# A change to a kernel

A Trainium2 kernel in Tile. Each change is traced through the code before it is run; then its result is given, and at the end why.

## The inputs

The reference program's inputs, by name, type and shape:

~~~text
x: float32 [128, 128, 256]
adj: int32 [128, 128, 128]
L0_gnn_weight: float32 [3, 256, 256]
L0_gnn_w_ih: float32 [768, 256]
L0_gnn_w_hh: float32 [768, 256]
L0_gnn_b_ih: float32 [768]
L0_gnn_b_hh: float32 [768]
L1_gnn_W: float32 [256, 256]
L1_gnn_a: float32 [1, 512]
~~~

## The kernel

This version passes the check below. Lines that stand in the diff are not repeated here, as marked.

~~~python
from contextlib import ExitStack
import concourse.bass as bass
import concourse.tile as tile
from concourse import mybir
from concourse.masks import make_identity
from concourse._compat import with_exitstack
F32 = mybir.dt.float32
I32 = mybir.dt.int32
AF = mybir.ActivationFunctionType
ALU = mybir.AluOpType
AX = mybir.AxisListType
P = 128
D = 256
C = D // P
G = 4
T = G * P
H = T // 2
NL = 3
EPS = 1e-5
ALPHA = 0.2
BIG = 1e30
@with_exitstack
def preln_gnn_kernel(
    ctx: ExitStack,
    tc: tile.TileContext,
    x: bass.AP,
    adj: bass.AP,
    weight_t: bass.AP,
    w_ih_t: bass.AP,
    w_hh_t: bass.AP,
    b_ih: bass.AP,
    b_hh: bass.AP,
    gat_w: bass.AP,
    gat_w_t: bass.AP,
    gat_a: bass.AP,
    out: bass.AP,
):
    nc = tc.nc
    B = x.shape[0]
    NG = B // G
    const = ctx.enter_context(tc.tile_pool(name="const", bufs=1))
# ... lines 42 to 47 stand in the diff
    def load(g):
        xt = io.tile([P, G, D], F32, tag="xt", name=f"xt_{g}")
        nc.sync.dma_start(xt, x[g * G : (g + 1) * G].rearrange("b t d -> t b d"))
        at = io.tile([P, G, P], I32, tag="at", name=f"at_{g}", bufs=2)
        nc.sync.dma_start(at, adj[g * G : (g + 1) * G].rearrange("b s t -> s b t"))
        return xt, at
    loaded = {0: load(0)}
    setup = ExitStack()
    once = setup.enter_context(tc.tile_pool(name="once", bufs=1))
    ident = const.tile([P, P], F32, name="ident")
    make_identity(nc, ident)
    mhalf = const.tile([P, G], F32, name="mhalf")
    nc.gpsimd.memset(mhalf, -0.5)
    wih = once.tile([P, C, 3 * D], F32, name="wih")
    nc.sync.dma_start(wih, w_ih_t.rearrange("(c p) o -> p c o", p=P))
    wt = once.tile([P, NL, C, D], F32, name="wt")
    nc.sync.dma_start(
        wt.rearrange("p l c d -> p (l c) d"),
        weight_t.rearrange("l (c p) d -> p (l c) d", p=P),
    )
    whh = once.tile([P, C, 3 * D], F32, name="whh")
    nc.sync.dma_start(whh, w_hh_t.rearrange("(c p) o -> p c o", p=P))
    bih = const.tile([P, 3 * C], F32, name="bih")
    nc.sync.dma_start(bih, b_ih)
    bhh = const.tile([P, 3 * C], F32, name="bhh")
    nc.sync.dma_start(bhh, b_hh)
    gw = once.tile([P, C, D], F32, name="gw")
    nc.sync.dma_start(gw, gat_w.rearrange("(c p) f -> p c f", p=P))
    gwt = const.tile([P, C, D], F32, name="gwt")
    nc.sync.dma_start(gwt, gat_w_t.rearrange("(c p) o -> p c o", p=P))
    ga = const.tile([P, 2 * C], F32, name="ga")
    nc.sync.dma_start(ga, gat_a)
    brz = const.tile([P, 2 * C], F32, name="brz")
    nc.vector.tensor_add(brz, bih[:, 0 : 2 * C], bhh[:, 0 : 2 * C])
    nc.vector.tensor_scalar_mul(brz, brz, 0.5)
    bhn = const.tile([P, C], F32, name="bhn")
    nc.vector.tensor_scalar_mul(bhn, bhh[:, 2 * C : 3 * C], 0.5)
    wf = once.tile([P, NL, C, 3 * D], F32, name="wf")
    for l in range(NL):
        for c in range(C):
            for n in range(2):
# ... lines 89 to 100 stand in the diff
    def stationary_sums(w, name):
        s = const.tile([P, 3, 7, P], F32, name=f"s_{name}")
        v = w.rearrange("p k (g o m) -> p k g o m", g=3, o=2)
        eng = nc.gpsimd
        w11, w21 = v[:, 0, :, 0, :], v[:, 0, :, 1, :]
        w12, w22 = v[:, 1, :, 0, :], v[:, 1, :, 1, :]
        eng.tensor_tensor(s[:, :, S1, :], w21, w22, ALU.add)
        eng.tensor_tensor(s[:, :, S2, :], s[:, :, S1, :], w11, ALU.subtract)
        eng.tensor_tensor(s[:, :, S3, :], w11, w21, ALU.subtract)
        eng.tensor_tensor(s[:, :, S4, :], w12, s[:, :, S2, :], ALU.subtract)
        eng.tensor_scalar(s[:, :, N22, :], w22, -1.0, None, ALU.mult)
        nc.scalar.copy(s[:, :, W11, :], w11)
        nc.scalar.copy(s[:, :, W12, :], w12)
        return s
    s_hh = stationary_sums(whh, "hh")
    s_f = [stationary_sums(wf[:, l], f"f{l}") for l in range(NL)]
    zero = once.tile([P, T], F32, name="zero")
    nc.vector.memset(zero, 0.0)
    c1 = ps_sum.tile([P, 2, T], F32, name="c1")
    c2 = ps_sum.tile([P, 2, H], F32, name="c2")
# ... lines 121 to 127 stand in the diff
    for i in range(2):
        pa = gate_bank(f"pa_{i}")
# ... lines 130 to 453 stand in the diff
    import concourse.bacc as bacc
    from concourse.bass_utils import run_bass_kernel_spmd
    def laid(a):
        return np.ascontiguousarray(a)
    arrays = {
        "in_x": laid(x),
        "in_adj": laid(adj),
        "in_weight_t": laid(np.asarray(L0_gnn_weight).transpose(0, 2, 1)),
        "in_w_ih_t": laid(np.asarray(L0_gnn_w_ih).T),
        "in_w_hh_t": laid(np.asarray(L0_gnn_w_hh).T),
        "in_b_ih": laid(np.asarray(L0_gnn_b_ih).reshape(-1, P).T),
        "in_b_hh": laid(np.asarray(L0_gnn_b_hh).reshape(-1, P).T),
        "in_gat_w": laid(L1_gnn_W),
        "in_gat_w_t": laid(np.asarray(L1_gnn_W).T),
        "in_gat_a": laid(np.asarray(L1_gnn_a).reshape(-1, P).T),
    }
    nc = bacc.Bacc("TRN2", target_bir_lowering=False, num_devices=1)
    args = [
        nc.dram_tensor(name, a.shape, mybir.dt.from_np(a.dtype), kind="ExternalInput").ap()
        for name, a in arrays.items()
    ]
    args.append(nc.dram_tensor("out_0", _OUT, F32, kind="ExternalOutput").ap())
    with tile.TileContext(nc) as tc:
        preln_gnn_kernel(tc, *args)
    r = run_bass_kernel_spmd(nc, [arrays], core_ids=[0])
    return r.results[0]["out_0"]
~~~

## The check

Each version is built for the chip and then run in the instruction-level simulator with its race detector on. The run must end, and the outputs must be finite and agree with the reference within bounds. A version can fail by a data race, a semaphore race, a deadlock, NaN or inf, wrong values, a read of memory that it has not written, or a refusal by the build. The simulator fills memory that was never written with NaN and refuses most reads of bytes that still belong to an earlier tile. Tile gives a tile its slot at its first write; tiles of one tag take their slots in the order in which the code first writes them, while other ready work may be reordered; a deadlock over slots is found when the kernel is built. The race detector takes semaphore waits and drains, with what follows from them, as order. Queue order serves between TensorE's matmuls and transposes, except in the row-tile case below; on another engine it does not order a compute instruction's write after an earlier compute instruction's read, whatever the distance. It also counts as data races, when nothing orders them, two engines on one PSUM bank and 32-partition quadrant, reads included; two matmuls from different row tiles of one tiling mode into one bank and quadrant; and two Pool instructions in which different Q7 cores both read or both write the same 16 partitions, the cores being counted from each operand's start partition. A wait on an engine's compute instruction covers its earlier compute instructions. Most reads of SBUF or PSUM bytes last written under another tensor's name are refused, padding included.

## Change 1, to the kernel above

~~~diff
--- before.py
+++ after.py
@@ -42,6 +42,9 @@
     io = ctx.enter_context(tc.tile_pool(name="io", bufs=6))
     ps_sum = ctx.enter_context(tc.tile_pool(name="ps_sum", bufs=1, space=bass.MemoryType.PSUM))
     ps_misc = ctx.enter_context(tc.tile_pool(name="ps_misc", bufs=3, space=bass.MemoryType.PSUM))
+    def on_pe(instruction):
+        tc.keep_in_program_order(instruction)
+    put = on_pe
     def misc_bank(name):
         return ps_misc.tile([P, T], F32, tag="misc", name=name)
     gate_bank = misc_bank
@@ -89,12 +92,14 @@
                 cols = slice(n * 3 * P, (n + 1) * 3 * P)
                 pw = gate_bank(f"pw_{l}_{c}_{n}")
                 for k in range(C):
-                    nc.tensor.matmul(
-                        pw[:, 0 : 3 * P],
-                        wt[:, l, k, c * P : (c + 1) * P],
-                        wih[:, k, cols],
-                        start=(k == 0),
-                        stop=(k == C - 1),
+                    on_pe(
+                        nc.tensor.matmul(
+                            pw[:, 0 : 3 * P],
+                            wt[:, l, k, c * P : (c + 1) * P],
+                            wih[:, k, cols],
+                            start=(k == 0),
+                            stop=(k == C - 1),
+                        )
                     )
                 nc.vector.tensor_copy(wf[:, l, c, cols], pw[:, 0 : 3 * P])
     S1, S2, S3, S4, N22, W11, W12 = range(7)
@@ -121,7 +126,7 @@
     u = ps_sum.tile([P, 2, H], F32, name="u")
     m7 = ps_sum.tile([P, 2, H], F32, name="m7")
     for bank in (c1[:, 0, :], c1[:, 1, :], c2.rearrange("p g t -> p (g t)")):
-        nc.tensor.matmul(bank, ident, zero, start=True, stop=True)
+        on_pe(nc.tensor.matmul(bank, ident, zero, start=True, stop=True))
     ab = once.tile([P, 2, C, P], F32, name="ab")
     nc.gpsimd.memset(ab, 1.0)
     wa = const.tile([P, 2, D], F32, name="wa")
@@ -130,324 +135,485 @@
         for k in range(C):
             col = i * C + k
             nc.vector.tensor_scalar_mul(ab[:, i, k, :], ab[:, i, k, :], ga[:, col : col + 1])
-            nc.tensor.matmul(
-                pa[:, 0:D], ab[:, i, k, :], gw[:, k, :], start=(k == 0), stop=(k == C - 1)
+            on_pe(
+                nc.tensor.matmul(
+                    pa[:, 0:D], ab[:, i, k, :], gw[:, k, :], start=(k == 0), stop=(k == C - 1)
+                )
             )
         nc.vector.tensor_copy(wa[:, i, :], pa[:, 0:D])
     setup.close()
     work = ctx.enter_context(tc.tile_pool(name="work", bufs=2))
     gate = ctx.enter_context(tc.tile_pool(name="gate", bufs=2))
     small = ctx.enter_context(tc.tile_pool(name="small", bufs=4))
-    def norm_scales(src, name):
+    PE, ACT, DVE, DVE2, POOL = "PE", "ACT", "DVE", "DVE2", "POOL"
+    HOP = 0.15
+    class Order:
+        def __init__(self):
+            self.free = dict.fromkeys((PE, ACT, DVE, POOL, "port"), 0.0)
+            self.tasks = []
+        def begin(self, engine, ready):
+            start = max(self.free[DVE if engine == DVE2 else engine], ready + HOP)
+            if engine in (DVE2, POOL):
+                start = max(start, self.free["port"])
+            return start
+        def take(self, engine, length, ready):
+            done = self.begin(engine, ready) + length
+            self.free[DVE if engine == DVE2 else engine] = done
+            if engine in (DVE2, POOL):
+                self.free["port"] = done
+            return done
+        def add(self, rank, generator):
+            task = [rank, generator, next(generator, None)]
+            if task[2] is not None:
+                self.tasks.append(task)
+                self.tasks.sort(key=lambda t: t[0])
+            return task
+        def issue(self, task):
+            done = self.take(*task[2])
+            try:
+                task[2] = task[1].send(done)
+            except StopIteration:
+                task[2] = None
+                self.tasks.remove(task)
+            return done
+        def fill(self, until, close=()):
+            while True:
+                best = None
+                for task in self.tasks:
+                    engine, length, ready = task[2]
+                    if engine == PE:
+                        continue
+                    start = self.begin(engine, ready)
+                    late = start + length > until + 0.1 if engine[:3] in close else start >= until
+                    if not late and (best is None or start < best[0] - 0.05):
+                        best = start, task
+                if best is None:
+                    return
+                self.issue(best[1])
+        def matmuls(self, most):
+            end = self.free[PE] + most
+            while True:
+                for task in self.tasks:
+                    engine, length, ready = task[2]
+                    if engine == PE and ready + HOP <= self.free[PE] + 0.05 and self.free[PE] < end:
+                        self.issue(task)
+                        break
+                else:
+                    return
+        def finish(self, tasks):
+            tasks = [t for t in tasks if t[2] is not None]
+            while tasks:
+                best = None
+                for task in self.tasks:
+                    start = self.begin(task[2][0], task[2][2])
+                    if best is None or start < best[0] - 0.05:
+                        best = start, task
+                self.issue(best[1])
+                tasks = [t for t in tasks if t[2] is not None]
+    order = Order()
+    def norm_scales(src, ready, name):
         st = small.tile([P, G, 6], F32, tag="st", name=f"st_{name}")
         mv = small.tile([P, G, 2], F32, tag="mv", name=f"mv_{name}")
         for k in range(G):
-            nc.vector.bn_stats(st[:, k, :], src[:, k, :])
-            nc.vector.bn_aggr(mv[:, k, :], st[:, k, :])
+            t = yield DVE, 0.31, ready
+            put(nc.vector.bn_stats(st[:, k, :], src[:, k, :]))
+            t = yield DVE, 0.1, t - HOP
+            put(nc.vector.bn_aggr(mv[:, k, :], st[:, k, :]))
+        t = yield DVE, 0.08, t - HOP
         ve = small.tile([P, G], F32, tag="ve", name=f"ve_{name}")
-        nc.vector.tensor_scalar_add(ve, mv[:, :, 1], EPS)
+        put(nc.vector.tensor_scalar_add(ve, mv[:, :, 1], EPS))
+        t = yield POOL, 1.05, t
         rstd = small.tile([P, G], F32, tag="rstd", name=f"rstd_{name}")
-        nc.gpsimd.tensor_tensor(rstd, ve, mhalf, ALU.pow)
+        put(nc.gpsimd.tensor_tensor(rstd, ve, mhalf, ALU.pow))
+        t = yield POOL, 0.2, t - HOP
         nm = small.tile([P, G], F32, tag="nmean", name=f"nmean_{name}")
-        nc.gpsimd.tensor_scalar(nm, mv[:, :, 0], -1.0, None, ALU.mult)
+        put(nc.gpsimd.tensor_scalar(nm, mv[:, :, 0], -1.0, None, ALU.mult))
+        t = yield POOL, 0.2, t - HOP
         nb = small.tile([P, G], F32, tag="nb", name=f"nb_{name}")
-        nc.gpsimd.tensor_tensor(nb, nm, rstd, ALU.mult)
-        return rstd, nb
-    def norm_apply(src, rstd, nb, name):
-        h = work.tile([P, G, D], F32, tag="h", name=f"h_{name}", bufs=5)
+        put(nc.gpsimd.tensor_tensor(nb, nm, rstd, ALU.mult))
+        return rstd, nb, t
+    def norm_apply(src, rstd, nb, ready, name):
+        h = None
         for k in range(G):
-            nc.scalar.activation(
+            t = yield ACT, 0.5, ready
+            if h is None:
+                h = work.tile([P, G, D], F32, tag="h", name=f"h_{name}", bufs=5)
+            put(nc.scalar.activation(
                 h[:, k, :], src[:, k, :], AF.Relu, bias=nb[:, k : k + 1], scale=rstd[:, k : k + 1]
-            )
-        return h
+            ))
+        return h, t
     def columns_tile(tag, name):
         return work.tile(
             [P, C, T], F32, tag=tag, name=f"{tag}_{name}", bufs=6 if tag == "hT" else 2
         )
     T1, D1, T2, T4, T3 = range(5)
-    def moving_sums(X, name, eng):
+    def moving_sums(X, ready, name, eng, engine, scale):
+        yield engine, 0.36 * scale, ready
         t = work.tile([P, 5, H], F32, tag=f"t{name[0]}", name=f"t_{name}")
-        eng.tensor_tensor(t[:, T3, :], X[:, 1, H:T], X[:, 0, H:T], ALU.subtract)
-        eng.tensor_tensor(t[:, T1 : D1 + 1, :], X[:, :, H:T], X[:, :, 0:H], ALU.subtract)
-        eng.tensor_tensor(t[:, T2, :], X[:, 1, H:T], t[:, T1, :], ALU.subtract)
-        eng.tensor_tensor(t[:, T4, :], t[:, D1, :], t[:, T1, :], ALU.subtract)
-        return t
-    def to_columns(h, name):
-        hT = columns_tile("hT", name)
+        put(eng.tensor_tensor(t[:, T3, :], X[:, 1, H:T], X[:, 0, H:T], ALU.subtract))
+        yield engine, 0.62 * scale, ready
+        put(eng.tensor_tensor(t[:, T1 : D1 + 1, :], X[:, :, H:T], X[:, :, 0:H], ALU.subtract))
+        yield engine, 0.36 * scale, ready
+        put(eng.tensor_tensor(t[:, T2, :], X[:, 1, H:T], t[:, T1, :], ALU.subtract))
+        done = yield engine, 0.36 * scale, ready
+        put(eng.tensor_tensor(t[:, T4, :], t[:, D1, :], t[:, T1, :], ALU.subtract))
+        return t, done
+    def to_columns(h, ready, name):
+        hT = None
         for c in range(C):
+            t = yield PE, 0.44, ready
+            if hT is None:
+                hT = columns_tile("hT", name)
             pt = misc_bank(f"pt_{name}_{c}")
             for k in range(G):
-                nc.tensor.transpose(
+                put(nc.tensor.transpose(
                     pt[:, k * P : (k + 1) * P], h[:, k, c * P : (c + 1) * P], ident
-                )
-            if c == 0:
-                nc.scalar.copy(hT[:, c, :], pt)
-            else:
-                nc.vector.tensor_copy(hT[:, c, :], pt)
-        return hT
-    def to_rows(hT, name):
+                ))
+            t = yield ACT, 0.57, t
+            put(nc.scalar.copy(hT[:, c, :], pt))
+        return hT, t
+    def to_rows(hT, ready, name):
         for half in range(G // 2):
+            t = yield PE, 0.44, ready
             pt = misc_bank(f"pr_{name}_{half}").rearrange("p (k d) -> p k d", d=D)
             for k in range(2):
                 for c in range(C):
-                    t = half * 2 + k
-                    nc.tensor.transpose(
-                        pt[:, k, c * P : (c + 1) * P], hT[:, c, t * P : (t + 1) * P], ident
-                    )
-            yield half, pt
-    def aggregate(h, hT, A, name):
-        aT = columns_tile("aT", name)
+                    n = half * 2 + k
+                    put(nc.tensor.transpose(
+                        pt[:, k, c * P : (c + 1) * P], hT[:, c, n * P : (n + 1) * P], ident
+                    ))
+            yield half, pt, t
+    def rows(s, ready, name):
+        parts = to_rows(s.hT, ready, name)
+        op = next(parts)
+        h = None
+        while True:
+            done = yield op
+            half, pt, t = parts.send(done)
+            t = yield ACT, 0.57, t
+            if h is None:
+                h = work.tile([P, G, D], F32, tag="h", name=f"h_{name}", bufs=5)
+            put(nc.scalar.copy(h[:, half * 2 : half * 2 + 2, :], pt))
+            op = next(parts, None)
+            if op is None:
+                return h, t
+    def hidden_sums(s, ready, name):
+        s.tH, s.tH_ready = yield from moving_sums(s.hT, ready, f"h_{name}", nc.gpsimd, POOL, 2.0)
+    def inputs(s, ready):
+        name = f"{s.g}_{s.l}"
+        s.hidden = order.add(1, hidden_sums(s, ready, name))
+        if s.l:
+            s.h, ready = yield from rows(s, ready, name)
+        aT = None
         for c in range(C):
+            t = yield PE, 0.9, ready
+            if aT is None:
+                aT = columns_tile("aT", name)
             pa = misc_bank(f"pa_{name}_{c}")
             for k in range(G):
-                nc.tensor.matmul(
+                put(nc.tensor.matmul(
                     pa[:, k * P : (k + 1) * P],
-                    h[:, k, c * P : (c + 1) * P],
-                    A[:, k, :],
+                    s.h[:, k, c * P : (c + 1) * P],
+                    s.A[:, k, :],
                     start=True,
                     stop=True,
-                )
-            if c == 0:
-                nc.scalar.copy(aT[:, c, :], pa)
-            else:
-                nc.vector.tensor_copy(aT[:, c, :], pa)
-        tH = moving_sums(hT, f"h_{name}", nc.gpsimd)
-        tA = moving_sums(aT, f"a_{name}", nc.vector)
-        return aT, tH, tA
-    def gru_step(l, hT, aT, tH, tA, name):
+                ))
+            t = yield ACT, 0.57, t
+            put(nc.scalar.copy(aT[:, c, :], pa))
+        s.aT = aT
+        s.tA, s.operands_ready = yield from moving_sums(aT, t, f"a_{name}", nc.vector, DVE2, 1.0)
+    def candidate(s, r, hn, v, ready):
+        for o in (1, 0):
+            s.v_ready[o] = yield DVE2, 0.62, ready[o]
+            put(nc.vector.scalar_tensor_tensor(
+                v[:, o, :], r[:, o, :], 1.0, hn[:, o, :], ALU.add, ALU.mult
+            ))
+    def state(s, v, z, d, ready):
+        old, new = s.hT, columns_tile("hT", f"{s.g}_{s.l}")
+        t = [0.0, 0.0]
+        for o in (1, 0):
+            n = v[:, o, :]
+            t[o] = yield ACT, 0.66, ready[o]
+            put(nc.scalar.activation(
+                n, n, AF.Tanh, bias=bih[:, 2 * C + o : 2 * C + o + 1], scale=1.0
+            ))
+            t[o] = yield POOL, 1.25, t[o]
+            put(nc.gpsimd.tensor_tensor(d[:, o, :], old[:, o, :], n, ALU.subtract))
+        for o in (1, 0):
+            n = v[:, o, :]
+            t[o] = yield DVE2, 0.62, t[o]
+            put(nc.vector.scalar_tensor_tensor(
+                d[:, o, :], z[:, o, :], 1.0, d[:, o, :], ALU.add, ALU.mult
+            ))
+            t[o] = yield DVE2, 0.62, t[o] - HOP
+            put(nc.vector.scalar_tensor_tensor(new[:, o, :], d[:, o, :], 0.5, n, ALU.mult, ALU.add))
+        s.hT = new
+        s.l += 1
+        if s.l < NL:
+            s.task = order.add(1, inputs(s, t[0]))
+        else:
+            order.add(2, epilogue(s, t[0]))
+    def gru_step(s, last):
+        name = f"{s.g}_{s.l}"
+        l, hT, aT, tH, tA = s.l, s.hT, s.aT, s.tH, s.tA
         def half(X, c, n):
             return X[:, c, n * H : (n + 1) * H]
         hid, given = (s_hh, hT, tH), (s_f[l], aT, tA)
-        def blocks(gates, pre, m):
-            def pair(to, weight, raw, sums, first=False):
-                for q, (gate_no, ends) in enumerate(gates):
-                    for i, (S, X, t) in enumerate(ends):
-                        nc.tensor.matmul(
-                            to(q), S[:, gate_no, weight, :], half(X, *raw) if raw else t[:, sums, :],
-                            start=first and q == 0 and i == 0, stop=(i == len(ends) - 1),
-                            skip_group_check=True,
-                        )
-            pair(lambda q: u[:, q, :], W11, (0, 0), None, first=True)
-            nc.scalar.copy(c1[:, :, 0:H], u)
-            pair(lambda q: m7[:, q, :], S3, None, T3, first=True)
-            pair(lambda q: u[:, q, :], S2, None, T2)
-            nc.scalar.copy(c2, u)
-            nc.vector.tensor_copy(m, m7)
-            yield
-            pair(lambda q: c1[:, q, 0:H], W12, (1, 0), None)
-            pair(lambda q: u[:, q, :], S1, None, T1)
-            nc.scalar.copy(c1[:, :, H:T], u)
-            nc.vector.tensor_tensor(pre[:, :, 1, :], u, m, ALU.add)
-            pair(lambda q: c2[:, q, :], N22, None, T4)
-            nc.vector.tensor_tensor(pre[:, :, 0, :], c2, m, ALU.add)
-            pair(lambda q: c1[:, q, H:T], S4, (1, 1), None)
-        def sums(pre, q, o):
-            return pre[:, q, :, :].rearrange("p n t -> p (n t)") if o else c1[:, q, :]
-        pre = gate.tile([P, 2, 2, H], F32, tag="pre", name=f"pre_{name}", bufs=1)
-        m = gate.tile([P, 2, H], F32, tag="m", name=f"m_{name}", bufs=1)
-        yield from blocks([(0, (hid, given)), (1, (hid, given))], pre, m)
+        def product(gates, to, weight, raw, sums, ready=0.0, first=False, close=()):
+            for q, (gate_no, ends) in enumerate(gates):
+                for i, (S, X, t) in enumerate(ends):
+                    put(nc.tensor.matmul(
+                        to(q), S[:, gate_no, weight, :], half(X, *raw) if raw else t[:, sums, :],
+                        start=first and q == 0 and i == 0, stop=(i == len(ends) - 1),
+                        skip_group_check=True,
+                    ))
+            admit()
+            done = order.take(PE, 1.3, ready)
+            order.fill(done, close)
+            order.matmuls(1.0)
+            return done
+        def blocks(no, gates):
+            m = gate.tile([P, 2, H], F32, tag="m", name=f"m_{name}_{no}")
+            c22 = gate.tile([P, 2, H], F32, tag="c22", name=f"c22_{name}_{no}")
+            done = product(gates, lambda q: u[:, q, :], W11, (0, 0), None, banks["u"], True, (ACT,))
+            t = order.take(ACT, 0.57, max(done, banks["c1"]))
+            put(nc.scalar.copy(c1[:, :, 0:H], u))
+            done = product(gates, lambda q: m7[:, q, :], S3, None, T3, 0.0, True, (ACT,))
+            tm = order.take(ACT, 0.57, done)
+            put(nc.scalar.copy(m, m7))
+            done = product(gates, lambda q: u[:, q, :], S2, None, T2, t, False, (DVE,))
+            t = order.take(DVE, 0.62, max(done, tm, banks["c2"]))
+            put(nc.vector.tensor_tensor(c2, u, m, ALU.add))
+            product(gates, lambda q: c1[:, q, 0:H], W12, (1, 0), None)
+            done = product(gates, lambda q: u[:, q, :], S1, None, T1, t, False, (ACT,))
+            t = order.take(ACT, 0.57, done)
+            put(nc.scalar.copy(c1[:, :, H:T], u))
+            order.fill(t, (DVE,))
+            tc22 = banks["u"] = order.take(DVE, 0.62, t)
+            put(nc.vector.tensor_tensor(c22, u, m, ALU.add))
+            done = product(gates, lambda q: c2[:, q, :], N22, None, T4, 0.0, False, (ACT, DVE))
+            yield c22, tc22, done
+            done = product(
+                gates, lambda q: c1[:, q, H:T], S4, (1, 1), None, t, False, (ACT, DVE)
+            )
+            yield c22, tc22, done
+        phase = blocks(0, [(0, (hid, given)), (2, (hid,))])
+        c22, t22, done = next(phase)
         r = gate.tile([P, C, T], F32, tag="r", name=f"r_{name}", bufs=1)
+        hn = gate.tile([P, C, T], F32, tag="hn", name=f"hn_{name}", bufs=1)
+        v = gate.tile([P, C, T], F32, tag="v", name=f"v_{name}")
+        def reset(o, cols, src, length, ready):
+            t = order.take(ACT, length, ready)
+            put(nc.scalar.activation(
+                r[:, o, cols], src, AF.Tanh, bias=brz[:, o : o + 1], scale=0.5
+            ))
+            return t
+        def state_half(o, cols, src, length, ready):
+            t = order.take(DVE, length, ready)
+            put(nc.vector.tensor_scalar(
+                hn[:, o, cols], src, bhh[:, 2 * C + o : 2 * C + o + 1], 0.5, ALU.add, ALU.mult
+            ))
+            return t
+        low, high, full = slice(0, H), slice(H, T), slice(0, T)
+        reset(1, low, c2[:, 0, :], 0.38, done)
+        tb = reset(1, high, c22[:, 0, :], 0.38, t22)
+        banks["c2"] = state_half(1, low, c2[:, 1, :], 0.38, done)
+        ta = state_half(1, high, c22[:, 1, :], 0.38, t22)
+        _, _, done = next(phase)
+        t = reset(0, full, c1[:, 0, :], 0.64, done)
+        banks["c1"] = max(t, state_half(0, full, c1[:, 1, :], 0.64, done))
+        s.v_ready = [0.0, 0.0]
+        half_task = order.add(0, candidate(s, r, hn, v, (banks["c1"], max(ta, tb))))
+        phase = blocks(1, [(1, (hid, given)), (2, (given,))])
+        c22, t22, done = next(phase)
+        order.finish([half_task])
+        order.finish([last])
         z = gate.tile([P, C, T], F32, tag="z", name=f"z_{name}", bufs=1)
-        for o in (0, 1):
-            for q, to in ((0, r), (1, z)):
-                nc.scalar.activation(
-                    to[:, o, :], sums(pre, q, o),
-                    AF.Tanh, bias=brz[:, q * C + o : q * C + o + 1], scale=0.5,
-                )
-        yield
-        pre = gate.tile([P, 2, 2, H], F32, tag="pre2", name=f"pre2_{name}", bufs=1)
-        m = gate.tile([P, 2, H], F32, tag="m2", name=f"m2_{name}", bufs=1)
-        yield from blocks([(2, (hid,)), (2, (given,))], pre, m)
-        hn = gate.tile([P, C, T], F32, tag="hn", name=f"hn_{name}", bufs=1)
-        new = columns_tile("hT", name)
-        for o in range(C):
-            nc.scalar.activation(
-                hn[:, o, :], sums(pre, 0, o), AF.Identity, bias=bhn[:, o : o + 1], scale=0.5
-            )
-            v = gate.tile([P, T], F32, tag="v", name=f"v_{name}_{o}")
-            nc.vector.scalar_tensor_tensor(v, r[:, o, :], 1.0, hn[:, o, :], ALU.add, ALU.mult)
-            nc.vector.tensor_add(v, v, sums(pre, 1, o))
-            n = v
-            nc.scalar.activation(
-                n, v, AF.Tanh, bias=bih[:, 2 * C + o : 2 * C + o + 1], scale=1.0
-            )
-            d = gate.tile([P, T], F32, tag="d", name=f"d_{name}_{o}")
-            nc.gpsimd.tensor_tensor(d, hT[:, o, :], n, ALU.subtract)
-            nc.vector.scalar_tensor_tensor(d, z[:, o, :], 1.0, d, ALU.add, ALU.mult)
-            nc.vector.scalar_tensor_tensor(new[:, o, :], d, 0.5, n, ALU.mult, ALU.add)
-        yield
-        return new
+        d = gate.tile([P, C, T], F32, tag="d", name=f"d_{name}", bufs=1)
+        def update(o, cols, src, length, ready):
+            t = order.take(ACT, length, ready)
+            put(nc.scalar.activation(
+                z[:, o, cols], src, AF.Tanh, bias=brz[:, C + o : C + o + 1], scale=0.5
+            ))
+            return t
+        def add_half(o, cols, src, length, ready):
+            t = order.take(DVE, length, max(ready, s.v_ready[o]))
+            put(nc.vector.tensor_tensor(v[:, o, cols], v[:, o, cols], src, ALU.add))
+            return t
+        tz = update(1, low, c2[:, 0, :], 0.38, done)
+        banks["c2"] = max(tz, add_half(1, low, c2[:, 1, :], 0.38, done))
+        update(1, high, c22[:, 0, :], 0.38, t22)
+        tv = add_half(1, high, c22[:, 1, :], 0.38, t22)
+        _, _, done = next(phase)
+        t0 = add_half(0, full, c1[:, 1, :], 0.62, done)
+        t = update(0, full, c1[:, 0, :], 0.64, done)
+        banks["c1"] = max(t, t0)
+        return order.add(0, state(s, v, z, d, (t0, tv)))
+    banks = dict.fromkeys(("u", "c1", "c2"), 0.0)
     class Group:
         def __init__(self, g):
-            self.g = g
+            self.g, self.l = g, 0
             self.xt, self.at = loaded.pop(g) if g in loaded else load(g)
-    def prologue(s):
+    def prologue(s, ready):
         g = s.g
+        t = yield DVE, 0.36, ready
         s.A = work.tile([P, G, P], F32, tag="A", name=f"A_{g}", bufs=4)
-        nc.vector.tensor_scalar(s.A, s.at, 0.0, None, ALU.not_equal)
-        rstd, nb = norm_scales(s.xt, f"a{g}")
-        yield
-        s.h = norm_apply(s.xt, rstd, nb, f"a{g}")
-        yield
-        s.hT = to_columns(s.h, f"a{g}")
-        s.ready = True
-    def inputs(s, l):
-        g = s.g
-        if l:
-            s.h = work.tile([P, G, D], F32, tag="h", name=f"h_{g}_{l}", bufs=5)
-            for half, pt in to_rows(s.hT, f"{g}_{l}"):
-                rows = slice(half * 2, half * 2 + 2)
-                if half == 0:
-                    nc.scalar.copy(s.h[:, rows, :], pt)
-                else:
-                    nc.vector.tensor_copy(s.h[:, rows, :], pt)
-        yield
-        s.operands = aggregate(s.h, s.hT, s.A, f"{g}_{l}")
-    def step(s, l):
-        s.hT = yield from gru_step(l, s.hT, *s.operands, f"{s.g}_{l}")
-    def epilogue(s):
+        put(nc.vector.tensor_scalar(s.A, s.at, 0.0, None, ALU.not_equal))
+        rstd, nb, t = yield from norm_scales(s.xt, ready, f"a{g}")
+        s.h, t = yield from norm_apply(s.xt, rstd, nb, t, f"a{g}")
+        s.hT, s.hT_ready = yield from to_columns(s.h, t, f"a{g}")
+    def epilogue(s, ready):
         g = s.g
         x1 = s.xt
-        for half, pt in to_rows(s.hT, f"{g}_o"):
-            rows = slice(half * 2, half * 2 + 2)
-            nc.vector.tensor_add(x1[:, rows, :], x1[:, rows, :], pt)
-        off = work.tile([P, G, P], F32, tag="off", name=f"off_{g}", bufs=1)
-        nc.gpsimd.tensor_scalar(off, s.A, -1.0, BIG, ALU.add, ALU.mult)
-        rstd, nb = norm_scales(x1, f"b{g}")
-        yield
-        h = norm_apply(x1, rstd, nb, f"b{g}")
-        yield
+        parts = to_rows(s.hT, ready, f"{g}_o")
+        op = next(parts)
+        while op is not None:
+            done = yield op
+            half, pt, t = parts.send(done)
+            t = yield DVE, 0.62, t
+            n = slice(half * 2, half * 2 + 2)
+            put(nc.vector.tensor_add(x1[:, n, :], x1[:, n, :], pt))
+            op = next(parts, None)
+        rstd, nb, t = yield from norm_scales(x1, t - HOP, f"b{g}")
+        h, t = yield from norm_apply(x1, rstd, nb, t, f"b{g}")
         v = small.tile([P, 2, G], F32, tag="s", name=f"s_{g}")
         for i in (1, 0):
             for k in range(G):
+                t = yield DVE2, 0.47, t
                 junk = work.tile([P, D], F32, tag="junk", name=f"junk_{g}_{k}_{i}", bufs=1)
-                nc.vector.scalar_tensor_tensor(
+                put(nc.vector.scalar_tensor_tensor(
                     junk, h[:, k, :], 1.0, wa[:, i, :], ALU.mult, ALU.mult,
                     accum_out=v[:, i, k : k + 1],
-                )
-        yield
+                ))
+        t = yield PE, 0.44, t
         p2 = misc_bank(f"ps2_{g}")
         for k in range(G):
-            nc.tensor.transpose(
+            put(nc.tensor.transpose(
                 p2[:, k * P : (k + 1) * P], v[:, 1, k : k + 1].to_broadcast([P, P]), ident
-            )
-        e = work.tile([P, G, P], F32, tag="e", name=f"e_{g}")
+            ))
+        ready = t
+        e = None
         for k in range(G):
-            nc.scalar.activation(
+            t = yield ACT, 0.3, ready
+            if e is None:
+                e = work.tile([P, G, P], F32, tag="e", name=f"e_{g}")
+            put(nc.scalar.activation(
                 e[:, k, :], p2[:, k * P : (k + 1) * P], AF.Identity,
                 bias=v[:, 0, k : k + 1], scale=1.0,
-            )
-        yield
+            ))
         le = e
-        nc.vector.scalar_tensor_tensor(le, e, ALPHA, e, ALU.mult, ALU.max)
-        nc.gpsimd.tensor_tensor(le, le, off, ALU.add)
-        yield
+        t = yield DVE2, 0.62, t
+        put(nc.vector.scalar_tensor_tensor(le, e, ALPHA, e, ALU.mult, ALU.max))
+        off_ready = yield POOL, 0.6, ready
+        off = work.tile([P, G, P], F32, tag="off", name=f"off_{g}", bufs=1)
+        put(nc.gpsimd.tensor_scalar(off, s.A, -1.0, BIG, ALU.add, ALU.mult))
+        live.remove(s)
+        t = yield POOL, 1.25, max(t, off_ready)
+        put(nc.gpsimd.tensor_tensor(le, le, off, ALU.add))
+        t = yield DVE, 0.62, t
         nm = small.tile([P, G], F32, tag="nm", name=f"nm_{g}")
-        nc.vector.tensor_reduce(nm, le, AX.X, ALU.max, negate=True)
+        put(nc.vector.tensor_reduce(nm, le, AX.X, ALU.max, negate=True))
         pr = le
+        ready = t
         total = small.tile([P, G], F32, tag="total", name=f"total_{g}")
         for k in range(G):
-            nc.scalar.activation(
+            t = yield ACT, 0.5, ready
+            put(nc.scalar.activation(
                 pr[:, k, :], le[:, k, :], AF.Exp, bias=nm[:, k : k + 1], scale=1.0,
                 accum_out=total[:, k : k + 1],
-            )
-        yield
-        inv = small.tile([P, G], F32, tag="inv", name=f"inv_{g}")
-        nc.vector.reciprocal(inv, total)
-        rs = small.tile([P, G], F32, tag="rs", name=f"rs_{g}")
-        nc.vector.scalar_tensor_tensor(rs, nm, BIG / 10, inv, ALU.is_lt, ALU.mult)
+            ))
+        ready = t
+        t = yield PE, 0.44, ready
         pp = misc_bank(f"pp_{g}")
         for k in range(G):
-            nc.tensor.transpose(pp[:, k * P : (k + 1) * P], pr[:, k, :], ident)
+            put(nc.tensor.transpose(pp[:, k * P : (k + 1) * P], pr[:, k, :], ident))
+        t = yield ACT, 0.57, t
         prT = work.tile([P, G, P], F32, tag="prT", name=f"prT_{g}")
-        nc.scalar.copy(prT.rearrange("p k s -> p (k s)"), pp)
-        yield
-        hs = work.tile([P, C, T], F32, tag="hs", name=f"hs_{g}")
+        put(nc.scalar.copy(prT.rearrange("p k s -> p (k s)"), pp))
+        yield DVE, 0.1, ready
+        inv = small.tile([P, G], F32, tag="inv", name=f"inv_{g}")
+        put(nc.vector.reciprocal(inv, total))
+        yield DVE, 0.1, ready
+        rs = small.tile([P, G], F32, tag="rs", name=f"rs_{g}")
+        put(nc.vector.scalar_tensor_tensor(rs, nm, BIG / 10, inv, ALU.is_lt, ALU.mult))
+        ready = t
+        hs = None
         for c in range(C):
+            t = yield PE, 0.9, ready
+            if hs is None:
+                hs = work.tile([P, C, T], F32, tag="hs", name=f"hs_{g}")
             pq = misc_bank(f"pq_{g}_{c}")
             for k in range(G):
-                nc.tensor.matmul(
+                put(nc.tensor.matmul(
                     pq[:, k * P : (k + 1) * P],
                     h[:, k, c * P : (c + 1) * P],
                     prT[:, k, :],
                     start=True,
                     stop=True,
-                )
-            if c == 0:
-                nc.scalar.copy(hs[:, c, :], pq)
-            else:
-                nc.vector.tensor_copy(hs[:, c, :], pq)
-        yield
+                ))
+            t = yield ACT, 0.57, t
+            put(nc.scalar.copy(hs[:, c, :], pq))
+        ready = t
         for half in range(G // 2):
+            t = yield PE, 1.73, ready
             po = misc_bank(f"po_{g}_{half}").rearrange("p (k d) -> p k d", d=D)
             for j in range(2):
                 k = half * 2 + j
                 for c in range(C):
-                    nc.tensor.matmul(
+                    put(nc.tensor.matmul(
                         po[:, j, :], hs[:, c, k * P : (k + 1) * P], gwt[:, c, :],
                         start=(c == 0), stop=(c == C - 1),
-                    )
+                    ))
             for j in range(2):
                 k = half * 2 + j
-                nc.vector.scalar_tensor_tensor(
+                t2 = yield DVE, 0.4, t
+                put(nc.vector.scalar_tensor_tensor(
                     x1[:, k, :], po[:, j, :], rs[:, k : k + 1], x1[:, k, :], ALU.mult, ALU.add
-                )
+                ))
         nc.sync.dma_start(out[g * G : (g + 1) * G].rearrange("b t d -> t b d"), x1)
     pending = list(range(NG))
-    waiting = []
-    before, after = [], []
-    def light():
-        for queue in (after, before):
-            if queue and next(queue[0], "end") == "end":
-                queue.pop(0)
+    waiting, live = [], []
+    LIVE = 4
     def admit():
-        if pending:
+        if pending and not waiting and len(live) < LIVE:
             s = Group(pending.pop(0))
+            live.append(s)
+            s.prologue = order.add(3, prologue(s, order.free[PE] + 8.0 if s.g > 1 else 0.0))
             waiting.append(s)
-            before.append(prologue(s))
     def enter():
+        while pending and not waiting:
+            order.finish([t for t in order.tasks if t[0] == 2][:1])
+            admit()
         if not waiting:
             return None
         s = waiting.pop(0)
-        while not getattr(s, "ready", False):
-            if next(before[0], "end") == "end":
-                before.pop(0)
-        s.l = 0
+        order.finish([s.prologue])
+        s.task = order.add(1, inputs(s, s.hT_ready))
+        s.state = s.task
         admit()
         return s
     admit()
-    admit()
     lanes = [enter(), None]
-    made = [inputs(lanes[0], 0), None]
+    last = lanes[0].task
     turn = 0
     while lanes[0] or lanes[1]:
         me, other = turn % 2, (turn + 1) % 2
         turn += 1
         if lanes[other] is None:
             lanes[other] = enter()
-            made[other] = inputs(lanes[other], 0) if lanes[other] else None
         s = lanes[me]
         if s is None:
             continue
-        for _ in made[me]:
-            pass
-        quarters = step(s, s.l)
-        for q in range(4):
-            next(quarters)
-            if q in (1, 2) and made[other]:
-                next(made[other], None)
-            light()
-        next(quarters, None)
-        s.l += 1
-        if s.l < NL:
-            made[me] = inputs(s, s.l)
-        else:
-            after.append(epilogue(s))
-            lanes[me] = made[me] = None
-    while after:
-        for queue in list(after):
-            if next(queue, "end") == "end":
-                after.remove(queue)
+        order.finish([s.state])
+        order.finish([s.task, s.hidden])
+        at = max(s.operands_ready, s.tH_ready) - 1.3
+        order.free[PE] = max(order.free[PE], at)
+        final = s.l == NL - 1
+        last = s.state = gru_step(s, last)
+        if final:
+            lanes[me] = None
+    while order.tasks:
+        order.finish(list(order.tasks))
 _OUT = (128, 128, 256)
 def kernel(x, adj, L0_gnn_weight, L0_gnn_w_ih, L0_gnn_w_hh, L0_gnn_b_ih, L0_gnn_b_hh, L1_gnn_W, L1_gnn_a):
     import numpy as np
~~~

### Trace

1. Hunks in order.
   - Hunk 1 adds `on_pe`, which calls `tc.keep_in_program_order`, and `put = on_pe`.
   - Hunks 2 and 3 wrap the `pw` and zero matmuls of the setup.
   - Hunk 4 turns the helpers into generators driven by `Order`. It moves most tile() calls to just before their first write and rewrites `blocks`: `c22` is new, `c2` now receives `u + m`, and the gates pair as (0,2) then (1,2). The tags `pre`, `pre2` and `m2` go, and `v` and `d` become `[P, C, T]`.
   - The driver gets `live`, `LIVE = 4`, a loop in `enter` and calls of `order.finish`.

2. PSUM. `c1` is 2 × 512 × 4 = 4096 bytes, so 2 banks. `c2`, `u` and `m7` take 1 each and `misc` takes 3: 8 in all, unchanged.

3. SBUF gate pool.
   - Before: pre 4096, m 2048, r 4096, z 4096, pre2 4096, m2 2048, hn 4096, v 2×2048, d 2×2048 = 32768 bytes.
   - After: m 2×2048, c22 2×2048, r 4096, hn 4096, v 2×4096, z 4096, d 4096 = 32768 bytes.
   - The work, small and io tags keep their shapes and bufs. There is no growth.

4. Is the block algebra kept?
   - `u` starts with W11·X11, and `c1` low copies it. S2·T2 is added, and `c2 = u + m`. Then `u` gains S1·T1, `c1` high copies it, and `c22 = u + m`.
   - `c2` gains N22·T4. Formerly `c2 = u`, then N22, then `pre0 = c2 + m`. The sum is the same, reordered.
   - Old `pre[:, q, 0]` is now `c2[:, q]` and old `pre[:, q, 1]` is now `c22[:, q]`. The calls use `low` with `c2` and `high` with `c22`. They match.

5. Written bits. The start flag falls only on q=0, i=0 of the first product into `u` or `m7`. As the Trainium skill's PSUM page states, it clears the whole bank over the written quadrants, so q=1 overwrites at its first matmul and adds after. In block 0, q=1 has one end and q=0 has two, and both fit. `c1` and `c2` never see a start after the zero matmuls over their full 512 columns, so their bits stay set. The DVE write of `c2` changes no bits, so N22 adds to it.

6. Gate arithmetic. `state_half` gives (x + bhh)·0.5, equal to the old Identity with the halved bias. `reset` uses `brz[:, o]` and `update` uses `brz[:, C + o]`. Candidate forms (r+1)·hn, `add_half` adds the given half, and tanh takes the bih bias. `order.finish([half_task])` stands before every `add_half`, so `v` is written before it is read.

7. Operand legality. `tensor_tensor(c2, u, m)` has one PSUM input and an fp32 PSUM output. `add_half` has at most one PSUM input. The Pool operands are all SBUF. `bhh` was loaded earlier as a const.

8. Do ACT and DVE meet in a bank? `reset(1, low, c2[:, 0, :])` on ACT and `state_half(1, low, c2[:, 1, :])` on DVE share bank c2, and the `u` copy and the `c22` add share bank u. These are same-tensor pairs, which Tile serializes per bank. `c1[:, 0]` and `c1[:, 1]` are separate banks.

9. Generator protocol. `issue` takes the time, then `send(done)` emits the instruction. `to_rows` alternates between an op tuple and (half, pt, t). `rows` and `epilogue` yield the op, take `parts.send(done)`, and `next(parts, None)` returns the next op or None. For half 0, 1 and the end this lines up. Nested `order.add` calls inside `inputs` and `state` advance other generators only.

10. Can state be stale? Turn 0 has g0 l=0 with `last` its inputs task, already finished. At turn 2, `order.finish([s.state])` runs `state`, which sets `s.hT`, increments `s.l` and replaces `s.task`. Only then is `[s.task, s.hidden]` evaluated. At turn 4 `final` is true and the lane empties; the state task is finished inside turn 5 through `last`, and it adds the epilogue. The closing `while order.tasks` drains the rest.

11. Can `enter` spin in Python? That needs pending groups, an empty `waiting`, four live and no rank-2 task. On entry one lane is live and at most one group has an unfinished state, so the other two live groups are epilogues at rank 2. Finishing one passes `live.remove(s)`. It ends.

12. Slots with order kept.
   - r, hn, z, d (1 buf each): the readers of r and hn are emitted by `finish([half_task])` in the prior step. Those of z and d are emitted by `finish([last])` before the new z and d.
   - v (2): the previous step's v may be live while this one is written; the one before is done.
   - m, c22 (2): readers stand in the same block or just after.
   - A (4): `admit` requires fewer than 4 live, and `off`, the last reader, is emitted before `live.remove`.
   - hT (6): 4 live groups plus one `new`, since only one state is pending, gives 5.
   - aT, th, ta (2): one per lane, and a lane's old set is consumed before its next inputs.

13. Tag h (5) is not bounded by LIVE, because an epilogue past `off` still holds h. Groups end in pairs: g0 at turn 4, g1 at turn 5. Near turn 6 the holders are g0 and g1 epilogues, g3 and g4 prologues, and g2's until its aggregate: 5. In turn 7, g2's row tile follows the release of its prologue tile and of g3's. The middle and last groups repeat the pattern. It fits, though with no slot spare.

14. Tag off (1). Its write and its add are neighbouring Pool yields of one generator. Another epilogue would have to write its own `off` between them; the two are about one step, some 20 model µs, apart. e, prT and hs hold 2, enough for two epilogues. xt holds 6: 4 live plus two past `off`.

15. Tag misc (3). Each task holds one bank from its PE op to its reader. Inputs, one prologue and two epilogues could make four. Would that close a cycle? One way is a fourth write emitted, then a product and its ACT copy, with no misc reader between. `fill(done, close)` runs after each product and before the copy, and emits a ready 0.57 reader that fits in 1.3. A cycle needs four holders and a busy ACT together, which the model's loads make unlikely.

16. Setup. Only the setup PE work is ordered: pw, zero matmuls, pa, in emission order, and their inputs come from instructions emitted earlier. `once` tiles are read only before `setup.close()`. The inner semantics of `keep_in_program_order` are not in the printed lines.

17. Weighing. The arithmetic, bits, operand rules and fixed-tag slots close. What stays open is a slot cycle through `misc` or `h`. The riskiest new access is the first write of the fourth `misc` holder, closed by `order.fill(done, close)` ahead of each dependent copy. The forecast is a pass, with a build-time deadlock as the main alternative.

Verdict before the run: it passes the check (chance of passing: 79 in 100).

### Result

The version passed the check. It also gave the right result on a Trainium2 chip.

## Why change 1 passed

A near version deadlocked:

~~~text
DeadlockException: Deadlock detected!
Tile xt_6_1982 (needed by I-1983, InstDMACopy from kernel.py::53) is waiting for a slot of tag 'xt' of pool 'io' (bufs=6); all of that tag's slots are held by xt_0_67, xt_1_217, xt_2_282, xt_3_319, xt_4_983, xt_5_1133.
Tile at_6_1984 (needed by I-1985, InstDMACopy from kernel.py::55) is waiting for a slot of tag 'at' of pool 'io' (bufs=2); all of that tag's slots are held by at_4_985, at_5_1135.
Tile A_4_1055 (needed by I-1056, InstTensorScalarPtr from kernel.py::460) is waiting for a slot of tag 'A' of pool 'work' (bufs=4); all of that tag's slots are held by A_0_221, A_1_235, A_2_352, A_3_389.
[cut]
~~~

From that version to this one:

~~~diff
--- before.py
+++ after.py
@@ -368,4 +368,5 @@
                         skip_group_check=True,
                     ))
+            admit()
             done = order.take(PE, 1.3, ready)
             order.fill(done, close)
@@ -507,4 +508,5 @@
         off = work.tile([P, G, P], F32, tag="off", name=f"off_{g}", bufs=1)
         put(nc.gpsimd.tensor_scalar(off, s.A, -1.0, BIG, ALU.add, ALU.mult))
+        live.remove(s)
         t = yield POOL, 1.25, max(t, off_ready)
         put(nc.gpsimd.tensor_tensor(le, le, off, ALU.add))
@@ -571,11 +573,16 @@
         nc.sync.dma_start(out[g * G : (g + 1) * G].rearrange("b t d -> t b d"), x1)
     pending = list(range(NG))
-    waiting = []
+    waiting, live = [], []
+    LIVE = 4
     def admit():
-        if pending:
+        if pending and not waiting and len(live) < LIVE:
             s = Group(pending.pop(0))
+            live.append(s)
             s.prologue = order.add(3, prologue(s, order.free[PE] + 8.0 if s.g > 1 else 0.0))
             waiting.append(s)
     def enter():
+        while pending and not waiting:
+            order.finish([t for t in order.tasks if t[0] == 2][:1])
+            admit()
         if not waiting:
             return None
@@ -586,5 +593,4 @@
         admit()
         return s
-    admit()
     admit()
     lanes = [enter(), None]
~~~

The weak place is tag `A`, with `bufs=4`. Its last reader per group is `put(nc.gpsimd.tensor_scalar(off, s.A, -1.0, BIG, ALU.add, ALU.mult))`, midway through the epilogue, while a later group's `A` is written at the start of its prologue. Engine work is kept in emission order, so an `A` write emitted before the `off` that frees its slot can block the work leading to that `off`.

The near version admitted a group at every `enter()` plus a second `admit()` at the start. Four groups were admitted by turn 0, g4 at turn 5 and g5 at turn 6. The message fits: `A_4_1055` waits while `A_0_221`, `A_1_235`, `A_2_352` and `A_3_389` hold the slots; `at_4_985` and `at_5_1135` stay held, and `xt_6_1982` waits. The link back, g0's epilogue queued behind `I-1056`, is likely; the printed part names no such pair.

Here `if pending and not waiting and len(live) < LIVE:` lets a fifth group in only after `live.remove(s)`, which follows emission of that last reader. `not waiting` also keeps at most one group ahead. The `admit()` in `product` retries later, and the loop in `enter` finishes an epilogue when none waits. The rule comes from the check's slot statement, the message and the code.

The trace in hindsight. The forecast was right. Step 12 decided it: "`admit` requires fewer than 4 live, and `off`, the last reader, is emitted before `live.remove`".

Step 10 is false in "At turn 2, `order.finish([s.state])` runs `state`": turn 1's `gru_step` has already run `order.finish([last])`, where `last` is that same task. The order it needed still holds.

Steps 13, 14 and 15 rest on guesses about timing: no printed line bounds epilogues past `off` at two, nor `h` holders at five, nor `misc` holders. The pass settles that no slot cycle arose there. Step 12 omits tag `at` (2 slots), one of those that ran out in the near version; `not waiting` guards it. Step 16's doubt about `keep_in_program_order` is settled only as far as this build and these runs.

To carry over. When a change fixes program order and starts groups ahead, find each long-lived tag's last reader and check that the admission guard releases a place only after that reader is emitted, with a limit no larger than the tag's `bufs`, or that the tag's `bufs` also cover the groups whose place was released before their last reader.
